# A change to a kernel

A Trainium2 kernel in Tile. Each change is traced through the code before it is run; then its result is given, and at the end why.

## The inputs

From the reference program:

~~~python
kernel_name = 'mk_conv_preact_d4_conv_nchw96_7231a2'
~~~

The reference program's inputs, by name, type and shape:

~~~text
x: float32 [4, 96, 64, 64]
L0_conv_kv_w: float32 [192, 96]
L0_conv_q_w: float32 [96, 96]
L0_conv_lepe_w: float32 [96, 1, 5, 5]
L0_conv_lepe_b: float32 [96]
L0_conv_proj_w: float32 [96, 96]
L0_conv_proj_b: float32 [96]
L1_conv_in_proj_w: float32 [384, 96]
L1_conv_conv_w: float32 [192, 1, 3, 3]
L1_conv_conv_b: float32 [192]
L1_conv_x_proj_w: float32 [4, 38, 192]
L1_conv_dt_proj_w: float32 [4, 192, 6]
L1_conv_dt_proj_b: float32 [4, 192]
L1_conv_A_log: float32 [4, 192, 16]
L1_conv_Ds: float32 [4, 192]
L1_conv_ln_g: float32 [192]
L1_conv_ln_b: float32 [192]
L1_conv_c1_w: float32 [384, 192, 1, 1]
L1_conv_c1_b: float32 [384]
L1_conv_bn1_g: float32 [384]
L1_conv_bn1_b: float32 [384]
L1_conv_bn1_m: float32 [384]
L1_conv_bn1_v: float32 [384]
L1_conv_c2_w: float32 [384, 1, 3, 3]
L1_conv_c2_b: float32 [384]
L1_conv_bn2_g: float32 [384]
L1_conv_bn2_b: float32 [384]
L1_conv_bn2_m: float32 [384]
L1_conv_bn2_v: float32 [384]
L1_conv_c3_w: float32 [96, 384, 1, 1]
L1_conv_c3_b: float32 [96]
L1_conv_se1_w: float32 [48, 96]
L1_conv_se1_b: float32 [48]
L1_conv_se2_w: float32 [96, 48]
L1_conv_se2_b: float32 [96]
L2_conv_kernel: float32 [96, 96, 3, 3]
L3_conv_conv1_w: float32 [96, 96, 1, 1]
L3_conv_conv1_b: float32 [96]
L3_conv_bn_g: float32 [96]
L3_conv_bn_b: float32 [96]
L3_conv_lin_w: float32 [96, 96]
L3_conv_lin_b: float32 [96]
L3_conv_dw1_w: float32 [96, 1, 3, 3]
L3_conv_dw1_b: float32 [96]
L3_conv_dw2_w: float32 [96, 1, 3, 3]
L3_conv_dw2_b: float32 [96]
L3_conv_ag1_w: float32 [48, 96, 1, 1]
L3_conv_ag1_b: float32 [48]
L3_conv_ag2_w: float32 [96, 48, 1, 1]
L3_conv_ag2_b: float32 [96]
L3_conv_ln_g: float32 [96]
L3_conv_ln_b: float32 [96]
L3_conv_sq1_w: float32 [24, 48, 1, 1]
L3_conv_sq2_w: float32 [24, 48, 1, 1]
L3_conv_gwc_w: float32 [96, 12, 3, 3]
L3_conv_gwc_b: float32 [96]
L3_conv_pwc1_w: float32 [96, 24, 1, 1]
L3_conv_pwc2_w: float32 [72, 24, 1, 1]
L3_conv_fin_w: float32 [96, 96]
L3_conv_fin_b: float32 [96]
L3_conv_ss_in_w: float32 [384, 96]
L3_conv_ss_conv_w: float32 [192, 1, 3, 3]
L3_conv_ss_conv_b: float32 [192]
L3_conv_ss_xproj_w: float32 [4, 38, 192]
L3_conv_ss_dt_w: float32 [4, 192, 6]
L3_conv_ss_dt_b: float32 [4, 192]
L3_conv_ss_Alog: float32 [768, 16]
L3_conv_ss_D: float32 [768]
L3_conv_ss_outn_g: float32 [192]
L3_conv_ss_outn_b: float32 [192]
L3_conv_ss_out_w: float32 [96, 192]
~~~

## The kernel

This version passes the check below. Parts that the changes do not touch are left out, as marked.

~~~python
from contextlib import ExitStack
import numpy as np
import concourse.bass as bass
import concourse.tile as tile
from concourse import mybir
from concourse._compat import with_exitstack
F32 = mybir.dt.float32
BF16 = mybir.dt.bfloat16
AF = mybir.ActivationFunctionType
ALU = mybir.AluOpType
AX = mybir.AxisListType
PSUM = bass.MemoryType.PSUM
DRAM = bass.MemoryType.DRAM
B, C, H, W = 4, 96, 64, 64
L = H * W
E = 2 * C
R, N = 6, 16
HEADS, HD = 3, 32
M = (H // 2) * (W // 2)
PADW = 66
PADN = PADW * PADW
LEPE = 68 * 68
BIG = LEPE + L
CH = 1024
NCH = L // CH
PCH = 512
DTROW = {"l1_": 0, "l3_": 32}
DT0 = {"l1_": 0, "l3_": 2 * N}
BC0 = {"l1_": R, "l3_": 0}
# ... lines 30 to 36 stand in the diff
EXP_SAFE = 60.0
ALWAYS = ("l1_xp", "l3_xp", "dtw", "l1_alog")
def _weights(i):
    def halves(w):
        return w.reshape(2, 96, *w.shape[1:]).swapaxes(0, 1)
    def rows(w):
        out = np.zeros((96, *w.shape[1:]), np.float32)
        out[: w.shape[0]] = w
        return out
    def col(w):
        return w.reshape(-1, 1)
    p = {}
    kv = i["L0_conv_kv_w"].reshape(HEADS, 2, HD, C)
    p["l0_k"] = kv[:, 0].reshape(C, C).T
    p["l0_v"] = kv[:, 1].reshape(C, C).T
    p["l0_q"] = i["L0_conv_q_w"].T
    for k in ("l0_k", "l0_q"):
        p[k + "4"] = np.concatenate([p[k], p[k][:, -HD:]], axis=1)
    p["l0_lepe"] = i["L0_conv_lepe_w"].reshape(C, 25)
    p["l0_lepe_b"] = col(i["L0_conv_lepe_b"])
    p["l0_proj"] = i["L0_conv_proj_w"].T
    p["l0_proj_b"] = col(i["L0_conv_proj_b"])
    def scan(tag, in_w, conv_w, conv_b, xp, dtw, dtb, alog, d):
        p[tag + "in"] = in_w.T
        p[tag + "conv"] = halves(conv_w.reshape(E, 9))
        p[tag + "conv_b"] = halves(conv_b)
        o = np.roll(np.arange(R + 2 * N), DT0[tag])
        p[tag + "xp"] = halves(xp[:, o].transpose(2, 0, 1))
        p.setdefault("dtw", np.zeros((96, 4, E), np.float32))
# ... lines 66 to 100 left out
    sq = np.zeros((96, 2, 24), np.float32)
# ... lines 102 to 112 left out
    y2[:24, 72:] = np.eye(24, dtype=np.float32)
# ... lines 114 to 116 left out
def _constants(i):
    c = {}
    c["ident"] = np.eye(128, dtype=np.float32)
    g = np.zeros((128, 96), np.float32)
# ... lines 121 to 123 left out
    c["ones"] = np.ones((128, 96), np.float32)
    c["mean1"] = np.full((128, 96), 1.0 / 96.0, np.float32)
    c["mean2"] = np.full((128, 96), 1.0 / 192.0, np.float32)
    s = np.zeros((128, 184), np.float32)
    s[np.arange(128), 88 + np.arange(128) % 8] = 1.0
    c["addn"] = s
# ... lines 130 to 142 stand in the diff
    s = np.zeros((128, 4, N, 8), np.float32)
    for r in range(96):
        s[r, r % 32 // 8, :, r % 8] = 1.0
    c["spread"] = s.reshape(128, 4, 128)
    return c
def _layout(parts):
    at, n = {}, 0
    for k, v in parts.items():
        m = int(np.prod(v.shape[1:]))
        at[k] = (n, m, v.shape[1:])
        n += m
    return at
def _view(t, slot, rows=None):
    n, m, shape = slot
    v = t[: rows or t.shape[0], n : n + m]
    if len(shape) == 1:
# ... lines 159 to 177 left out
def general(ctx: ExitStack, tc: tile.TileContext, x, wts, cst, out, wat, cat):
    nc = tc.nc
    keep = ctx.enter_context(tc.tile_pool(name="keep", bufs=1))
    small = ctx.enter_context(tc.tile_pool(name="small", bufs=2))
    ps = ctx.enter_context(tc.tile_pool(name="ps", bufs=2, space=PSUM))
    X = keep.tile([96, L], F32, name="X")
    X1 = keep.tile([96, L], F32, name="X1")
    U = keep.tile([96, BIG], F32, name="U")
    Y = keep.tile([96, BIG], F32, name="Y")
# ... lines 187 to 189 left out
    sel = keep.tile([96, 2 * N], BF16, name="sel")
# ... lines 191 to 195 left out
    def wv(name, rows=None):
        return _view(wt, wat[name], rows)
    ident, group, ones, mean1, mean2 = (_view(ct, cat[k]) for k in ("ident", "group", "ones", "mean1", "mean2"))
    for j, v in enumerate((GN_EPS, -float(np.log(PHI_EPS)), 1.0)):
        nc.gpsimd.memset(cols[:, j : j + 1], v)
    eps, logeps, one = (cols[:, j : j + 1] for j in range(3))
# ... lines 202 to 219 left out
        return ps.tile([128, PCH], F32, tag="one", name="one")
    def img(t):
        return t.rearrange("p (a b) -> p a b", b=W)
    def mm(o, lhsT, rhs, first=True, last=True):
        nc.tensor.matmul(o, lhsT=lhsT, rhs=rhs, start=first, stop=last)
# ... lines 225 to 284 left out
    def diagonals(pool, w, taps):
        d = pool.tile([96, taps, 96], F32, tag="diag", name="diag")
        nc.gpsimd.tensor_tensor(
            d,
            ident[:96, :96].unsqueeze(1).to_broadcast([96, taps, 96]),
            w.unsqueeze(2).to_broadcast([96, taps, 96]),
            ALU.mult,
        )
        return d
    def conv(o, weight, src, j, k=3, more=()):
        n = k * k
        for t in range(n):
            rhs = src[:, 8 * j + t // k : 8 * j + t // k + 8, t % k : t % k + W]
            mm(o, weight[:, t, :], rhs, t == 0, t == n - 1 and not more)
        for m, (lhsT, rhs) in enumerate(more):
            mm(o, lhsT, rhs, False, m == len(more) - 1)
    def layer_norm(pool, parts, mean, gains):
# ... lines 302 to 305 left out
        for h, v in enumerate(parts):
            nc.vector.tensor_sub(v, v, p1[:96])
            sq = pool.tile([96, PCH], F32, tag="ln_sq", name="ln_sq")
# ... lines 309 to 314 left out
    def layer0():
        group_norm(img(X1))
        with tc.tile_pool(name="l0", bufs=1) as l0:
            vpad = U[:, :LEPE].rearrange("p (a b) -> p a b", b=68)
            keys = [U[:33, LEPE : LEPE + L], Y[:33, PADN : PADN + L]]
            feat = Y[:, :L]
            samp = l0.tile([96, 34, 34], F32, name="samp")
            dist = l0.tile([96, 34, 34], F32, name="dist")
# ... lines 323 to 327 left out
            with tc.tile_pool(name="l0a", bufs=2) as l0a:
# ... lines 329 to 334 left out
                vT = l0a.tile([128, L // 128, HEADS, 64], F32, name="vT", bufs=1)
# ... lines 336 to 356 left out
                    top = l0a.tile([128, 8, 4], F32, tag="top", name="top")
# ... lines 358 to 379 left out
                        ex = l0a.tile([128, M], F32, tag="ex", name="ex")
# ... lines 381 to 385 left out
                    rs = l0a.tile([32, M], F32, tag="rs", name="rs", bufs=1)
# ... lines 387 to 392 left out
            with tc.tile_pool(name="l0b", bufs=2) as l0b:
# ... lines 394 to 396 left out
                        lg = l0b.tile([96, 9, M], F32, name="lg", bufs=1)
                        for k in range(9):
                            pr = l0b.tile([96, 32, 32], F32, tag="pr", name="pr")
# ... lines 400 to 422 left out
            with tc.tile_pool(name="l0c", bufs=1) as l0c:
# ... lines 424 to 434 left out
    def in_conv(tag, src):
        with tc.tile_pool(name=tag + "conv", bufs=2) as pool:
# ... lines 437 to 449 left out
    def scan(tag, kinds, gated):
        A = decay[tag]
# ... lines 452 to 454 left out
        with tc.tile_pool(name=tag + "scan", bufs=2) as pool, tc.tile_pool(name=tag + "state", bufs=1) as state:
# ... lines 456 to 464 left out
            def project(k, c):
                kind, j0 = kinds[k], c * CH
                bc = big()
                for e in range(2):
                    for h in range(2):
                        mm(bc[:96, bass.ts(e, PCH)], rows3[:, h, k, :],
                           _order(u(h), kind, j0 + e * PCH, PCH), h == 0, h == 1)
                parts = pool.tile([96, CH], BF16, tag="parts", name="parts")
                mid = pool.tile([96, CH], BF16, tag="mid", name="mid", bufs=1)
                rest = pool.tile([96, CH], F32, tag="t", name="rest", bufs=1)
                nc.scalar.copy(parts, bc[:96])
                nc.vector.tensor_sub(rest, bc[:96], parts)
                nc.scalar.copy(mid, rest)
                nc.scalar.copy(parts[32:64], mid[32:64])
                nc.vector.tensor_sub(parts[64:96], rest[64:96], mid[64:96])
                dt = big()
                for e in range(2):
                    for h in range(2):
                        mm(dt[:R, bass.ts(e, PCH)], wv(tag + "xp")[:, h, k, DT0[tag] : DT0[tag] + R],
                           _order(u(h), kind, j0 + e * PCH, PCH), h == 0, h == 1)
                dts = pool.tile([d0 + R, CH], F32, tag="dts", name="dts", bufs=1)
                nc.scalar.copy(dts[d0:], dt[:R])
                chunk[k, c] = parts, dts
# ... lines 488 to 499 left out
                S = pool.tile([96, CH], F32, tag="S", name="S")
# ... lines 501 to 588 left out
    def layer1():
# ... lines 590 to 594 left out
        with tc.tile_pool(name="l1p", bufs=2) as pool:
# ... lines 596 to 604 left out
        with tc.tile_pool(name="l1q", bufs=2) as pool:
# ... lines 606 to 622 left out
            sums = pool.tile([96, 8], F32, name="sums", bufs=1)
            for j in range(8):
# ... lines 625 to 633 left out
                nc.scalar.activation(t3[:, bass.ts(j, PCH)], p[:96], AF.Identity, bias=wv("l1_c3_b"),
                                     accum_out=sums[:, j : j + 1])
# ... lines 636 to 648 left out
    def layer2():
        pad = upad(0)
# ... lines 651 to 668 left out
    def depthwise_silu(name, pad, dst):
        with tc.tile_pool(name=name, bufs=1) as pool:
            dg = diagonals(pool, wv(f"l3_{name}_w"), 9)
# ... lines 672 to 675 left out
    def layer3(b):
        tag = "l3_"
        group_norm(img(u(0)))
        with tc.tile_pool(name="stem", bufs=2) as pool:
# ... lines 680 to 683 left out
        with tc.tile_pool(name="l3p", bufs=2) as pool:
# ... lines 685 to 729 left out
            for j in range(8):
# ... lines 731 to 734 left out
                nc.scalar.activation(u(0)[:, js], p[:96], AF.Identity, bias=wv("l3_gwc_b"),
                                     accum_out=sums[:, 0, j : j + 1])
# ... lines 737 to 777 left out
def streams(ctx: ExitStack, tc: tile.TileContext, x, wts, cst, out, wat, cat, flag):
    nc = tc.nc
    keep = ctx.enter_context(tc.tile_pool(name="keep", bufs=1))
    small = ctx.enter_context(tc.tile_pool(name="small", bufs=2))
    ps = ctx.enter_context(tc.tile_pool(name="ps", bufs=2, space=PSUM))
    dram = ctx.enter_context(tc.tile_pool(name="dram", bufs=1, space=DRAM))
    sp = ctx.enter_context(tc.tile_pool(name="sp", bufs=2))
# ... lines 785 to 790 left out
    def wv(name, rows=None):
        return _view(wt, wat[name], rows)
    def cv(name):
        return _view(ct, cat[name])
    def staged(pool, *names):
        got = {}
        for k in names:
            n, m, _ = wat[k]
            t = pool.tile([96, m], F32, name=k, bufs=1)
            nc.sync.dma_start(out=t, in_=wts[:, n : n + m])
            got[k] = _view(t, (0, m, wat[k][2]))
        return got
    ident, group, ones = cv("ident"), cv("group"), cv("ones")
    mean = {1: cv("mean1"), 2: cv("mean2")}
    addn = cv("addn")
    for j, v in enumerate((GN_EPS, 1.0, -1.0)):
        nc.gpsimd.memset(cols[:, j : j + 1], v)
    eps, one, minus = (cols[:, j : j + 1] for j in range(3))
    spread = keep.tile([96, 4, 128], BF16, name="spread")
    with tc.tile_pool(name="spr", bufs=1) as T:
# ... lines 811 to 817 stand in the diff
    def mm(o, lhsT, rhs, first=True, last=True):
        nc.tensor.matmul(o, lhsT=lhsT, rhs=rhs, start=first, stop=last)
    solo = [True]
    spare = []
    def bank():
        if solo[0]:
            if not spare:
                t = ps.tile([128, CH], F32, tag="bx", name="bx")
                spare.extend((t[:, PCH:], t[:, :PCH]))
            return spare.pop()
        return ps.tile([128, PCH], F32, tag="one", name="one")
    def held():
        return ps.tile([128, PCH], F32, tag="one", name="held")
    def border(pad, k):
        n = pad.shape[1]
        for s in (pad[:, 0:k, :], pad[:, n - k : n, :], pad[:, k : n - k, 0:k], pad[:, k : n - k, n - k : n]):
# ... lines 834 to 863 left out
    for tag in ("l1_", "l3_"):
        decay[tag] = keep.tile([128, 4, E // 8], F32, name=tag + "decay")
        src = cv(tag + "alogn")
        if tag == "l3_":
            nc.scalar.activation(decay[tag], src, AF.Exp)
            src = decay[tag]
# ... lines 870 to 879 left out
    def group_norm(src, dst):
        st = small.tile([96, 8, 6], F32, name="gn_st")
        for j in range(8):
            nc.vector.bn_stats(st[:, j, :], src[:, bass.ts(j, PCH)])
        mv = small.tile([96, 2], F32, name="gn_mv")
        nc.vector.bn_aggr(mv, st.rearrange("p a b -> p (a b)"))
        p1 = bank()
        mm(p1[:96, 0:1], group[:96], mv[:, 0:1])
        g = small.tile([96, 2], F32, name="gn_g")
        nc.vector.tensor_copy(g[:, 0:1], p1[:96, 0:1])
        d = small.tile([96, 1], F32, name="gn_d")
        nc.vector.tensor_sub(d, mv[:, 0:1], g[:, 0:1])
        v = small.tile([96, 1], F32, name="gn_v")
        nc.vector.scalar_tensor_tensor(out=v, in0=d, scalar=d, in1=mv[:, 1:2], op0=ALU.mult, op1=ALU.add)
        p2 = bank()
        mm(p2[:96, 0:1], group[:96], v)
        inv_std(g[:, 1:2], p2[:96, 0:1])
# ... lines 897 to 903 stand in the diff
            ident[:96, :96].unsqueeze(1).to_broadcast([96, taps, 96]),
            w.unsqueeze(2).to_broadcast([96, taps, 96]),
            ALU.mult,
        )
        return d
    def conv(o, weight, src, j, k=3, more=()):
        n = k * k
        for t in range(n):
            rhs = src[:, 8 * j + t // k : 8 * j + t // k + 8, t % k : t % k + W]
# ... lines 913 to 918 stand in the diff
        pad = pool.tile([96, PADW, PADW], F32, name="upad", bufs=1)
        border(pad, 1)
        for h in range(2):
            for j in range(8):
                p = bank()
# ... lines 924 to 939 stand in the diff
    def layer_norm(pool, V, n, gains, each):
        acc = held()
        for j in range(8):
            js = bass.ts(j, PCH)
            p1 = bank()
            for h in range(n):
                mm(p1[:96], mean[n][:96], V[:, h, js], h == 0, h == n - 1)
            for h in range(n):
                nc.vector.tensor_sub(V[:, h, js], V[:, h, js], p1[:96])
                sq = pool.tile([96, PCH], F32, name="ln_sq", bufs=2)
                nc.scalar.activation(sq, V[:, h, js], AF.Square)
                mm(acc[:8], cv("means")[:96, n - 1, 7 - j : 15 - j], sq, j == 0 and h == 0, j == 7 and h == n - 1)
# ... lines 952 to 954 left out
        for j in range(8):
            js = bass.ts(j, PCH)
            p = bank()
            mm(p[:96], ident[:8, j : j + 1].to_broadcast([8, 96]), r)
            for h in range(n):
                nc.vector.scalar_tensor_tensor(out=V[:, h, js], in0=V[:, h, js], scalar=gains[:, h : h + 1],
                                               in1=p[:96], op0=ALU.mult, op1=ALU.mult)
            each(j)
            yield 1 + n
    def attention(b, xn, samp, dist):
        with tc.tile_pool(name="l0a", bufs=2) as pool:
            w = staged(pool, "l0_k4", "l0_q4", "l0_v")
            kk = pool.tile([128, L], F32, name="kk", bufs=1)
            qq = pool.tile([128, M], F32, name="qq", bufs=1)
            vT = pool.tile([128, L // 128, HEADS, 64], F32, name="vT", bufs=1)
            top = pool.tile([128, 2, 8], F32, name="top", bufs=1)
            nc.gpsimd.memset(vT[:, :, :, 32:64], 1.0)
            for n in range(0, L // 128, 4):
                p = bank()
                for m in range(4):
                    mm(p[:, 96 * m : 96 * m + 96], xn[:, bass.ts(n + m, 128)], w["l0_v"])
                nc.scalar.copy(vT[:, n : n + 4, :, 0:32], p[:, :384].rearrange("p (m h d) -> p m h d", m=4, d=HD))
                yield 2
            def project(dst, lhsT, rhs, m, j):
                p = bank()
                mm(p, lhsT, rhs)
                nc.scalar.copy(dst[:, bass.ts(j, PCH)], p)
                sq = pool.tile([128, PCH], F32, name="sq")
                nc.scalar.activation(sq, dst[:, bass.ts(j, PCH)], AF.Square)
                q = bank()
                mm(q, cv("heads"), sq)
                nc.vector.tensor_reduce(top[:, m, j : j + 1], q, AX.X, ALU.max)
            for j in range(8):
                project(kk, w["l0_k4"], xn[:, bass.ts(j, PCH)], 0, j)
                yield 2
            for j in range(2):
                project(qq, w["l0_q4"], samp[:, 1 + 16 * j : 17 + 16 * j, 1:33], 1, j)
                yield 2
            two = small.tile([128, 2], F32, name="two")
            nc.vector.tensor_reduce(two[:, 0:1], top[:, 0, :], AX.X, ALU.max)
# ... lines 995 to 1070 stand in the diff
            for j in range(4):
                nc.sync.dma_start(out=xn[:, bass.ts(j, CH)], in_=x[b][:, bass.ts(j, CH)])
            group_norm(xn, img(xn))
            yield 8
            with tc.tile_pool(name="p1d", bufs=1) as D:
                samp = D.tile([96, 34, 34], F32, name="samp")
                dist = D.tile([96, 34, 34], F32, name="dist")
                for t in (samp, dist):
                    border(t, 1)
                with tc.tile_pool(name="p1t", bufs=2) as T:
                    xv = xn.rearrange("p (i r j s) -> p i r j s", r=2, j=W // 2, s=2)
                    t0 = T.tile([96, 32, 32], F32, tag="t", name="t0")
                    t1 = T.tile([96, 32, 32], F32, tag="t", name="t1")
                    nc.vector.tensor_add(t0, xv[:, :, 0, :, 0], xv[:, :, 0, :, 1])
                    nc.vector.tensor_add(t1, xv[:, :, 1, :, 0], xv[:, :, 1, :, 1])
                    nc.vector.tensor_add(t0, t0, t1)
                    nc.vector.tensor_scalar(samp[:, 1:33, 1:33], t0, 0.25, None, ALU.mult)
                yield 2
                yield from attention(b, xn, samp, dist)
                with tc.tile_pool(name="p1f", bufs=1) as FP:
                    feat = FP.tile([96, L], F32, name="feat")
                    yield from neighbours(b, xn, samp, dist, feat)
                    with tc.tile_pool(name="l0c", bufs=1) as pool:
                        w = staged(pool, "l0_v", "l0_proj")
                        vpad = pool.tile([96, 68, 68], F32, name="vpad")
                        border(vpad, 2)
                        for j in range(8):
                            p = bank()
# ... lines 1099 to 1114 stand in the diff
                                                           in1=xn[:, js], op0=ALU.add, op1=ALU.add)
                            nc.sync.dma_start(out=res1[b][:, js], in_=xn[:, js])
                            yield 1
            group_norm(xn, img(xn))
            for j in range(4):
                nc.sync.dma_start(out=gate1[b][:, bass.ts(j, CH)], in_=xn[:, bass.ts(j, CH)])
            yield 8
            with tc.tile_pool(name="p1i", bufs=1) as pool:
                w = staged(pool, "l1_in")["l1_in"]
                yield from in_conv(pool, "l1_", b, w, xn)
    def directions(pool, b):
        V = pool.tile([96, 2, L], F32, name="V", bufs=1)
        with tc.tile_pool(name="dirs", bufs=1) as T:
            for h in range(2):
                t = T.tile([96, W, H], F32, name="yc")
# ... lines 1130 to 1138 left out
    def second(b):
        with tc.tile_pool(name="p2x", bufs=1) as PX:
            V = yield from directions(PX, b)
            with tc.tile_pool(name="p2n", bufs=2) as pool:
                wz = staged(pool, "l1_in")["l1_in"]
                def gate(j):
# ... lines 1145 to 1147 left out
                    for h in range(2):
                        p = bank()
                        mm(p[:96], wz[:, E + 96 * h : E + 96 * h + 96], xz)
                        nc.vector.scalar_tensor_tensor(out=V[:, h, js], in0=V[:, h, js],
                                                       scalar=wv("l1_ln_b")[:, h : h + 1], in1=p[:96],
                                                       op0=ALU.add, op1=ALU.mult)
# ... lines 1154 to 1160 stand in the diff
                    nc.gpsimd.memset(t[:, :, :, PADW - 1 : PADW], 0.0)
                nc.gpsimd.memset(band[0][:, :, 0, :], 0.0)
                sums = pool.tile([96, 8], F32, name="sums", bufs=1)
                for j in range(9):
                    here, last = band[j % 2], band[(j - 1) % 2]
                    if j < 8:
                        for q in range(4):
                            p = bank()
                            for h in range(2):
                                mm(p[:96], w["l1_c1"][:, h, bass.ts(q, 96)], V[:, h, bass.ts(j, PCH)], h == 0, h == 1)
                            nc.scalar.activation(here[:, q, 1:9, 1 : 1 + W], img(p[:96]), AF.Relu,
                                                 bias=bn1[1][:, q : q + 1], scale=bn1[0][:, q : q + 1])
                            yield 2
                    if j == 0:
                        nc.scalar.copy(band[1][:, :, 0, :], here[:, :, 8, :])
                        continue
                    if j < 8:
                        nc.scalar.copy(last[:, :, 9, :], here[:, :, 1, :])
                    else:
                        nc.gpsimd.memset(last[:, :, 9, :], 0.0)
# ... lines 1181 to 1190 stand in the diff
                    nc.scalar.activation(V[:, 0, bass.ts(j - 1, PCH)], p[:96], AF.Identity, bias=wv("l1_c3_b"),
                                         accum_out=sums[:, j - 1 : j])
                    if j < 8:
                        nc.scalar.copy(last[:, :, 0, :], here[:, :, 8, :])
                    yield 4
                s = small.tile([96, 1], F32, name="se_s")
                nc.vector.tensor_reduce(s, sums, AX.X, ALU.add)
                nc.vector.tensor_scalar(s, s, 1.0 / L, None, ALU.mult)
                p = bank()
                mm(p[:48, 0:1], wv("l1_se1"), s)
                s1 = small.tile([48, 1], F32, name="se_1")
                nc.scalar.activation(s1, p[:48, 0:1], AF.Relu, bias=wv("l1_se1_b", 48))
                p = bank()
                mm(p[:96, 0:1], w["l1_se2"][:48], s1)
                s2 = small.tile([96, 1], F32, name="se_2")
# ... lines 1206 to 1216 left out
        with tc.tile_pool(name="p2r", bufs=1) as R2:
            hp = R2.tile([96, PADW, PADW], F32, name="hp")
            border(hp, 1)
            with tc.tile_pool(name="p2b", bufs=2) as pool:
                X = pool.tile([96, L], F32, name="X", bufs=1)
                for j in range(4):
                    nc.sync.dma_start(out=X[:, bass.ts(j, CH)], in_=res1[b][:, bass.ts(j, CH)])
                pad = pool.tile([96, PADW, PADW], F32, name="pad2", bufs=1)
# ... lines 1225 to 1228 left out
                for j in range(8):
                    js = bass.ts(j, PCH)
                    p = bank()
                    conv(p[:96], w["l2_k"], pad, j)
# ... lines 1233 to 1235 left out
                group_norm(X, img(X))
                yield 8
                for j in range(8):
                    js = bass.ts(j, PCH)
                    p = bank()
                    mm(p[:96], w["l3_c1"], X[:, js])
                    r = pool.tile([96, PCH], F32, name="r")
                    nc.scalar.activation(r, p[:96], AF.Relu, bias=bn3[1], scale=bn3[0])
                    q = bank()
                    mm(q[:96], w["l3_lin"], r)
                    nc.scalar.activation(inner(hp, j), img(q[:96]), AF.Identity, bias=wv("l3_lin_b"))
# ... lines 1247 to 1260 stand in the diff
                    nc.scalar.activation(g1, p[:48], AF.Relu, bias=wv("l3_ag1_b", 48))
                    q = bank()
                    mm(q[:96], w["l3_ag2"][:48], g1)
                    g2 = pool.tile([96, PCH], F32, name="g2")
                    nc.scalar.activation(g2, q[:96], AF.Sigmoid, bias=wv("l3_ag2_b"))
                    nc.vector.tensor_mul(x2, x2, g2)
# ... lines 1267 to 1281 stand in the diff
            V = yield from directions(PX, b)
            yield from finish(PX, b, V)
    def finish(PX, b, V):
        with tc.tile_pool(name="p3", bufs=2) as pool:
            w = staged(pool, "l3_in", "l3_out")
            def gate(j):
# ... lines 1288 to 1290 left out
                for h in range(2):
                    p = bank()
# ... lines 1293 to 1322 left out
            for j in range(8):
# ... lines 1324 to 1326 left out
                nc.scalar.activation(V[:, 0, js], p[:96], AF.Identity, bias=wv("l3_gwc_b"),
                                     accum_out=sums[:, 0, j : j + 1])
# ... lines 1329 to 1371 left out
    sums = keep.tile([96, 2, NCH], F32, name="sums")
# ... lines 1373 to 1380 left out
    def project(g):
        s, b, tag, k, axis, back, c, _ = groups[g]
        src = u_row if axis == "r" else u_col
        us = []
        for h in range(2):
            t = sp.tile([96, CH], F32, name="us", bufs=3)
            nc.sync.dma_start(out=t, in_=src[h][b][:, natural(c, back)])
            us.append(t)
        pr = sp.tile([R + 2 * N, CH], F32, name="pr", bufs=1)
        for e in range(2):
            p = ps.tile([128, PCH], F32, tag="one", name="one")
            for h in range(2):
                mm(p[: R + 2 * N], wv(tag + "xp")[:, h, k, :], time(us[h], back, e * PCH, PCH), h == 0, h == 1)
            nc.scalar.copy(pr[:, bass.ts(e, PCH)], p[: R + 2 * N])
        rows = dram.tile([R + 2 * N, CH], F32, name="rows", bufs=2)
        nc.sync.dma_start(out=rows, in_=pr)
        bc = sp.tile([128, 2, CH], F32, name="bc", bufs=2)
        for m in range(2):
            n0 = BC0[tag] + m * N
            nc.sync.dma_start(out=bc[:, m, :], in_=rows[n0 : n0 + N, :].unsqueeze(1).to_broadcast([N, 8, CH]))
        low[g] = low[g + 1] = us, pr, bc
    def prepare(g):
        s, b, tag, k, axis, back, c, h = groups[g]
# ... lines 1404 to 1406 left out
        us, pr, bc = low.pop(g)
# ... lines 1408 to 1411 left out
            p = ps.tile([128, PCH], F32, tag="one", name="one")
# ... lines 1413 to 1416 left out
        nc.scalar.activation(t, t, AF.Exp, scale=-1.0)
# ... lines 1418 to 1436 left out
        parts = sp.tile([96, 3, CH], BF16, name="parts", bufs=2)
# ... lines 1438 to 1453 left out
    def drive(i):
        g, m = divmod(i, NG)
        s, b, tag, k, axis, back, c, h = groups[g]
        parts, _, bc, _ = ready[g]
# ... lines 1458 to 1462 left out
        nc.scalar.activation(a, a, AF.Exp, scale=decay[tag][:, k, NG * h + m : NG * h + m + 1])
        live[i].append(bx)
    def collect(i):
        g, m = divmod(i, NG)
        s, b, tag, k, axis, back, c, h = groups[g]
# ... lines 1468 to 1478 left out
        dst = (y_row if axis == "r" else y_col)[h][b][:, natural(c, back)]
# ... lines 1480 to 1493 left out
    def unit(i, total):
        g, m = divmod(i, NG)
        s, b, tag, k, axis, back, c, h = groups[g]
# ... lines 1497 to 1510 left out
    for _ in first(0):
# ... lines 1512 to 1514 left out
    per = total // len(SCANS)
    for _ in prepare(0):
# ... lines 1517 to 1522 left out
    for i in range(total):
        s, at = divmod(i, per)
# ... lines 1525 to 1536 left out
        if at == per - 2 * NG:
            for gen, _ in work:
                for _ in gen:
# ... lines 1540 to 1544 left out
        if m == NG - 4:
            for _ in prep:
                pass
        unit(i, total)
    for i in range(total - BEHIND, total):
        collect(i)
    solo[0] = True
# ... lines 1552 to 1558 stand in the diff
    mm(p[0:1, :128], m, ident)
    w = small.tile([1, 2], F32, name="worst_2")
    nc.vector.tensor_reduce(w[:, 0:1], p[0:1, :128], AX.X, ALU.max)
    nc.vector.tensor_scalar(w[:, 1:2], w[:, 0:1], 1.0, None, ALU.is_gt)
    nc.vector.tensor_copy(flag, w[:, 1:2])
def arrays(ins):
    parts, consts = _weights(ins), _constants(ins)
    return {
        "in_x": np.ascontiguousarray(ins["x"].reshape(B, C, L)),
        "in_w": np.concatenate([v.reshape(96, -1) for v in parts.values()], axis=1),
        "in_c": np.concatenate([v.reshape(128, -1) for v in consts.values()], axis=1),
    }
def kernel(**inputs):
    import concourse.bacc as bacc
    from concourse.bass_utils import run_bass_kernel_spmd
    ins = {k: np.asarray(v) for k, v in inputs.items()}
# ... lines 1575 to 1579 left out
    with tile.TileContext(nc) as tc:
        with tc.tile_pool(name="flag", bufs=1) as pool:
# ... lines 1582 to 1588 left out
~~~

## The check

Each version is built for the chip and then run in the instruction-level simulator with its race detector on. The run must end, and the outputs must be finite and agree with the reference within bounds. A version can fail by a data race, a semaphore race, a deadlock, NaN or inf, wrong values, a read of memory that it has not written, or a refusal by the build. The simulator fills memory that was never written with NaN and refuses most reads of bytes that still belong to an earlier tile. Tile gives a tile its slot at its first write; tiles of one tag take their slots in the order in which the code first writes them, while other ready work may be reordered; a deadlock over slots is found when the kernel is built.

## Change 1, to the kernel above

~~~diff
--- before.py
+++ after.py
@@ -30,7 +30,7 @@
 SCANS = (("l1_", 0), ("l1_", 1), ("l3_", 0), ("l3_", 1), ("l1_", 2), ("l1_", 3), ("l3_", 2), ("l3_", 3))
 BESIDE = ((("first", 1),), (("second", 0),), (("second", 1),), (("first", 2), ("third", 0)),
           (("first", 3), ("third", 1)), (("second", 2),), (("second", 3),), (("third", 2),))
-COST = {"first": 945, "second": 816, "third": 218}
+COST = {"first": 570, "second": 620, "third": 218}
 GN_EPS = 1e-5
 PHI_EPS = 1e-12
 PHI_SAFE = 10.0
@@ -130,13 +130,9 @@
     s = np.zeros((128, 2, 15), np.float32)
     s[:, 0, 7], s[:, 1, 7] = 1.0 / 96.0, 1.0 / 192.0
     c["means"] = s
-    s = np.zeros((128, 35), np.float32)
-    s[:, 17] = 1.0
-    c["pick"] = s
-    s = np.zeros((128, 18), np.float32)
-    s[:9, :9] = s[9:18, 9:] = 1.0
-    c["nine"] = s
-    c["fold"] = np.tile(np.eye(32, dtype=np.float32), (4, 1))
+    s = np.arange(34)[:, None] - np.arange(W)[None, :] // 2
+    s = np.tile((s >= 0) & (s <= 2), (3, 2)).astype(np.float32)
+    c["near"] = np.concatenate([s, np.zeros((26, 128), np.float32)])
     c["heads"] = np.kron(np.eye(4, dtype=np.float32), np.ones((32, 32), np.float32))
     for tag, w in (("l1_", i["L1_conv_A_log"]), ("l3_", i["L3_conv_ss_Alog"])):
         c[tag + "alogn"] = w.reshape(4, E // 8, 8, N).transpose(3, 2, 0, 1).reshape(128, 4, E // 8)
@@ -811,7 +807,7 @@
         t = T.tile([96, 4, 128], F32, name="t")
         nc.scalar.dma_start(out=t, in_=cst[:96, cat["spread"][0] :].rearrange("p (a b) -> p a b", b=128))
         nc.vector.tensor_copy(spread, t)
-    worst = keep.tile([128, B, 16], F32, name="worst")
+    worst = keep.tile([128, B, 20], F32, name="worst")
     nc.gpsimd.memset(worst, 0.0)
     def img(t):
         return t.rearrange("p (a b) -> p a b", b=W)
@@ -897,7 +893,9 @@
         for j in range(4):
             nc.vector.tensor_scalar(dst[:, 16 * j : 16 * j + 16, :], img(src)[:, 16 * j : 16 * j + 16, :],
                                     g[:, 0:1], g[:, 1:2], ALU.subtract, ALU.mult)
-    def diagonals(pool, w, taps, name="diag"):
+    def diagonals(pool, w, name="diag"):
+        taps = (w.shape[1] + 1) // 2
+        w = w[:, :taps]
         d = pool.tile([96, taps, 96], F32, tag=name, name=name, bufs=1)
         nc.gpsimd.tensor_tensor(
             d,
@@ -913,6 +911,17 @@
             mm(o, weight[:, t, :], rhs, t == 0, t == n - 1 and not more)
         for m, (lhsT, rhs) in enumerate(more):
             mm(o, lhsT, rhs, False, m == len(more) - 1)
+    def depthwise(p, diag, w, src, j, k=3):
+        n = diag.shape[1]
+        for t in range(n):
+            rhs = src[:, 8 * j + t // k : 8 * j + t // k + 8, t % k : t % k + W]
+            mm(p, diag[:, t, :], rhs, t == 0, t == n - 1)
+        yield n
+        for t in range(n, k * k):
+            nc.vector.scalar_tensor_tensor(
+                out=img(p), in0=src[:, 8 * j + t // k : 8 * j + t // k + 8, t % k : t % k + W],
+                scalar=w[:, t : t + 1], in1=img(p), op0=ALU.mult, op1=ALU.add)
+        yield 1
     def inner(pad, j):
         return pad[:, 1 + 8 * j : 9 + 8 * j, 1 : 1 + W]
     def in_conv(pool, tag, b, w, src):
@@ -924,16 +933,17 @@
                 mm(p[:96], w[:, bass.ts(h, 96)], src[:, bass.ts(j, PCH)])
                 nc.scalar.copy(inner(pad, j), img(p[:96]))
                 yield 1
-            dg = diagonals(pool, wv(tag + "conv")[:, h, :], 9)
+            dw = wv(tag + "conv")[:, h, :]
+            dg = diagonals(pool, dw)
             uc = pool.tile([96, W, H], F32, name="uc", bufs=1)
             for j in range(8):
                 p = bank()
-                conv(p[:96], dg, pad, j)
+                yield from depthwise(p[:96], dg, dw, pad, j)
                 ur = pool.tile([96, PCH], F32, name="ur", bufs=2)
                 nc.scalar.activation(ur, p[:96], AF.Silu, bias=wv(tag + "conv_b")[:, h : h + 1])
                 nc.sync.dma_start(out=u_row[h][b][:, bass.ts(j, PCH)], in_=ur)
                 nc.scalar.copy(uc[:, :, 8 * j : 8 * j + 8], ur.rearrange("p (a b) -> p b a", b=W))
-                yield 8
+                yield 1
             for j in range(4):
                 nc.sync.dma_start(out=u_col[h][b][:, bass.ts(j, CH)],
                                   in_=uc.rearrange("p a b -> p (a b)")[:, bass.ts(j, CH)])
@@ -995,76 +1005,60 @@
             nc.vector.tensor_reduce(two[:, 1:2], top[:, 1, 0:2], AX.X, ALU.max)
             nc.vector.scalar_tensor_tensor(out=worst[:, b, 8:9], in0=two[:, 0:1], scalar=1.0 / HD / EXP_SAFE**2,
                                            in1=two[:, 1:2], op0=ALU.mult, op1=ALU.mult)
-            for pair in (((0, 0), (1, 0)), ((0, 1), (1, 1)), ((2, 0), (3, 1))):
+            Q = M // 4
+            for pair in [((0, e), (1, e)) for e in range(4)] + [((2, 0), (3, 1)), ((2, 2), (3, 3))]:
                 av = held()
                 for n in range(L // 128):
+                    p = bank()
+                    ex = pool.tile([128, 2, Q], F32, name="ex", bufs=4)
                     for s, (r, e) in enumerate(pair):
                         rows = slice(32 * r, 32 * r + 32)
-                        p = bank()
-                        mm(p, kk[rows, bass.ts(n, 128)], qq[rows, bass.ts(e, PCH)])
-                        ex = pool.tile([128, PCH], F32, name="ex", bufs=4)
-                        nc.scalar.activation(ex, p, AF.Exp, scale=HD**-0.5)
-                        mm(av[64 * s : 64 * s + 64], vT[:, n, min(r, 2), :], ex, n == 0, n == L // 128 - 1)
-                    yield 4
-                rs = pool.tile([128, PCH], F32, name="rs", bufs=1)
+                        mm(p[:, bass.ts(s, Q)], kk[rows, bass.ts(n, 128)], qq[rows, bass.ts(e, Q)])
+                    nc.scalar.activation(ex.rearrange("p a b -> p (a b)"), p, AF.Exp, scale=HD**-0.5)
+                    for s, (r, e) in enumerate(pair):
+                        mm(av[64 * s : 64 * s + 64, :Q], vT[:, n, min(r, 2), :], ex[:, s, :], n == 0, n == L // 128 - 1)
+                    yield 1.5
+                rs = pool.tile([128, Q], F32, name="rs", bufs=1)
                 for s, (r, e) in enumerate(pair):
                     h = min(r, 2)
-                    nc.vector.reciprocal(rs[64 * s : 64 * s + 32], av[64 * s + 32 : 64 * s + 64])
+                    nc.vector.reciprocal(rs[64 * s : 64 * s + 32], av[64 * s + 32 : 64 * s + 64, :Q])
                     nc.vector.tensor_mul(
-                        dist[bass.ts(h, HD), 1 + 16 * e : 17 + 16 * e, 1:33],
-                        av[64 * s : 64 * s + 32].rearrange("p (a b) -> p a b", b=32),
+                        dist[bass.ts(h, HD), 1 + 8 * e : 9 + 8 * e, 1:33],
+                        av[64 * s : 64 * s + 32, :Q].rearrange("p (a b) -> p a b", b=32),
                         rs[64 * s : 64 * s + 32].rearrange("p (a b) -> p a b", b=32),
                     )
                 yield 1
     def neighbours(b, xn, samp, dist, feat):
         with tc.tile_pool(name="l0b", bufs=2) as pool:
-            xv = xn.rearrange("p (i r j s) -> p i r j s", r=2, j=W // 2, s=2)
-            fv = feat.rearrange("p (i r j s) -> p i r j s", r=2, j=W // 2, s=2)
-            sel = pool.tile([96, 18, 96], BF16, name="sel", bufs=1)
-            nc.gpsimd.tensor_copy(sel, cv("fold")[:96, :18].unsqueeze(2).to_broadcast([96, 18, 96]))
-            parts = [pool.tile([96, PCH], BF16, name=f"parts{m}", bufs=1) for m in range(2)]
-            for t in parts:
-                nc.gpsimd.memset(t, 0.0)
-            for r in range(2):
-                for e in range(2):
-                    ie = slice(16 * e, 16 * e + 16)
-                    lg = held()
-                    for i in range(18):
-                        s, k = i // 9, i % 9
-                        pr = pool.tile([96, 16, 32], F32, name="pr", bufs=3)
-                        nc.gpsimd.tensor_mul(pr, xv[:, ie, r, :, s],
-                                             samp[:, 16 * e + k // 3 : 16 * e + k // 3 + 16, k % 3 : k % 3 + 32])
-                        mm(lg[:18], cv("pick")[:96, 17 - i : 35 - i], pr.rearrange("p a b -> p (a b)"), i == 0, i == 17)
-                        yield 1
-                    rs = pool.tile([18, PCH], F32, name="rs9", bufs=1)
-                    nc.scalar.activation(rs, lg[:18], AF.Abs)
-                    nc.vector.tensor_reduce(worst[:18, b, 12 + 2 * r + e : 13 + 2 * r + e], rs, AX.X, ALU.max)
-                    ex = pool.tile([18, PCH], F32, name="ex9", bufs=1)
-                    nc.scalar.activation(ex, lg[:18], AF.Exp, scale=C**-0.5)
-                    p = bank()
-                    mm(p[:18], cv("nine")[:18], ex)
-                    nc.vector.reciprocal(rs, p[:18])
-                    nc.vector.tensor_mul(ex, ex, rs)
-                    pt = parts[e]
-                    mid = pool.tile([18, PCH], BF16, name="mid9", bufs=1)
-                    nc.scalar.copy(pt[:18], ex)
-                    nc.vector.tensor_sub(ex, ex, pt[:18])
-                    nc.scalar.copy(mid, ex)
-                    nc.scalar.copy(pt[32:50], mid)
-                    nc.vector.tensor_sub(pt[64:82], ex, mid)
-                    yield 3
-                    for s in range(2):
-                        fs = held()
-                        for k in range(9):
-                            p = bank()
-                            mm(p[:96], sel[:, 9 * s + k, :], pt)
-                            pd = pool.tile([96, PCH], F32, name="pd", bufs=2)
-                            nc.vector.tensor_mul(
-                                pd.rearrange("p (a b) -> p a b", b=32), p[:96].rearrange("p (a b) -> p a b", b=32),
-                                dist[:, 16 * e + k // 3 : 16 * e + k // 3 + 16, k % 3 : k % 3 + 32])
-                            mm(fs[:96], ident[:96, :96], pd, k == 0, k == 8)
-                            yield 1
-                        nc.scalar.copy(fv[:, ie, r, :, s], fs[:96].rearrange("p (a b) -> p a b", b=32))
+            dT = pool.tile([102, 32, 96], F32, name="dT", bufs=1)
+            for i in range(0, 32, 4):
+                p = bank()
+                for m in range(4):
+                    mm(p[:102, bass.ts(m, 96)], dist[:, i + m : i + m + 3, :].rearrange("p a b -> p (a b)"),
+                       ident[:96, :96])
+                nc.scalar.copy(dT[:, i : i + 4, :], p[:102, :384].rearrange("p (a b) -> p a b", b=96))
+                yield 1
+            for j in range(8):
+                p = bank()
+                for m in range(4):
+                    i = 4 * j + m
+                    mm(p[:102, bass.ts(m, 128)], samp[:, i : i + 3, :].rearrange("p a b -> p (a b)"),
+                       xn[:, bass.ts(i, 128)])
+                ex = pool.tile([102, 4, 128], F32, name="ex9")
+                flat = ex.rearrange("p a b -> p (a b)")
+                nc.scalar.activation(flat, p[:102], AF.Square, accum_out=worst[:102, b, 12 + j : 13 + j])
+                nc.scalar.activation(flat, p[:102], AF.Exp, scale=C**-0.5)
+                nc.gpsimd.tensor_tensor(ex, ex, cv("near")[:102].unsqueeze(1).to_broadcast([102, 4, 128]), ALU.mult)
+                yield 1
+                q = bank()
+                mm(q[:96], cv("ones")[:102], flat)
+                rs = pool.tile([96, PCH], F32, name="rs9", bufs=1)
+                nc.vector.reciprocal(rs, q[:96])
+                p = bank()
+                for m in range(4):
+                    mm(p[:96, bass.ts(m, 128)], dT[:, 4 * j + m, :], ex[:, m, :])
+                nc.vector.tensor_mul(feat[:, bass.ts(j, PCH)], p[:96], rs)
+                yield 2
     def first(b):
         with tc.tile_pool(name="p1", bufs=1) as P:
             xn = P.tile([96, L], F32, name="xn")
@@ -1099,16 +1093,16 @@
                             mm(p[:96], w["l0_v"], xn[:, bass.ts(j, PCH)])
                             nc.scalar.copy(vpad[:, 2 + 8 * j : 10 + 8 * j, 2 : 2 + W], img(p[:96]))
                             yield 1
-                        dg = diagonals(pool, wv("l0_lepe"), 25)
+                        dg = diagonals(pool, wv("l0_lepe"))
                         for j in range(4):
                             nc.sync.dma_start(out=xn[:, bass.ts(j, CH)], in_=x[b][:, bass.ts(j, CH)])
                         for j in range(8):
                             js = bass.ts(j, PCH)
                             p = bank()
-                            conv(p[:96], dg, vpad, j, 5)
+                            yield from depthwise(p[:96], dg, wv("l0_lepe"), vpad, j, 5)
                             nc.vector.scalar_tensor_tensor(out=feat[:, js], in0=p[:96], scalar=wv("l0_lepe_b"),
                                                            in1=feat[:, js], op0=ALU.add, op1=ALU.add)
-                            yield 22
+                            yield 1
                             q = bank()
                             mm(q[:96], w["l0_proj"], feat[:, js])
                             nc.vector.scalar_tensor_tensor(out=xn[:, js], in0=q[:96], scalar=wv("l0_proj_b"),
@@ -1154,7 +1148,7 @@
                 yield from layer_norm(pool, V, 2, wv("l1_ln_g"), gate)
             with tc.tile_pool(name="p2", bufs=2) as pool:
                 w = staged(pool, "l1_c1", "l1_c3", "l1_se2")
-                dg = [diagonals(pool, wv("l1_c2")[:, q, :], 9, f"dg{q}") for q in range(4)]
+                dg = [diagonals(pool, wv("l1_c2")[:, q, :], f"dg{q}") for q in range(4)]
                 band = [pool.tile([96, 4, 10, PADW], F32, name=f"band{m}", bufs=1) for m in range(2)]
                 for t in band:
                     nc.gpsimd.memset(t[:, :, :, 0:1], 0.0)
@@ -1181,10 +1175,10 @@
                     t2 = pool.tile([96, 4, PCH], F32, name="t2", bufs=1)
                     for q in range(4):
                         p = bank()
-                        conv(p[:96], dg[q], last[:, q], 0)
+                        yield from depthwise(p[:96], dg[q], wv("l1_c2")[:, q, :], last[:, q], 0)
                         nc.scalar.activation(t2[:, q, :], p[:96], AF.Relu,
                                              bias=bn2[1][:, q : q + 1], scale=bn2[0][:, q : q + 1])
-                        yield 8
+                        yield 1
                     p = bank()
                     for q in range(4):
                         mm(p[:96], w["l1_c3"][:, q, :], t2[:, q, :], q == 0, q == 3)
@@ -1247,14 +1241,14 @@
                     yield 2
             with tc.tile_pool(name="p2c", bufs=2) as pool:
                 w = staged(pool, "l3_ag2")
-                dg = diagonals(pool, wv("l3_dw2_w"), 9)
+                dg = diagonals(pool, wv("l3_dw2_w"))
                 for j in range(8):
                     js = bass.ts(j, PCH)
                     p = bank()
-                    conv(p[:96], dg, hp, j)
+                    yield from depthwise(p[:96], dg, wv("l3_dw2_w"), hp, j)
                     x2 = pool.tile([96, PCH], F32, name="x2")
                     nc.scalar.activation(x2, p[:96], AF.Silu, bias=wv("l3_dw2_b"))
-                    yield 8
+                    yield 1
                     p = bank()
                     mm(p[:48], wv("l3_ag1"), x2)
                     g1 = pool.tile([48, PCH], F32, name="g1")
@@ -1267,15 +1261,15 @@
                     nc.sync.dma_start(out=skip3[b][:, js], in_=x2)
                     yield 2
                 x1 = pool.tile([96, L], F32, name="x1", bufs=1)
-                dg = diagonals(pool, wv("l3_dw1_w"), 9)
+                dg = diagonals(pool, wv("l3_dw1_w"))
                 w = staged(pool, "l3_in")["l3_in"]
                 for j in range(8):
                     js = bass.ts(j, PCH)
                     p = bank()
-                    conv(p[:96], dg, hp, j)
+                    yield from depthwise(p[:96], dg, wv("l3_dw1_w"), hp, j)
                     nc.scalar.activation(x1[:, js], p[:96], AF.Silu, bias=wv("l3_dw1_b"))
                     nc.sync.dma_start(out=gate3[b][:, js], in_=x1[:, js])
-                    yield 8
+                    yield 1
                 yield from in_conv(pool, "l3_", b, w, x1)
     def third(b):
         with tc.tile_pool(name="p3x", bufs=1) as PX:
@@ -1552,7 +1546,7 @@
     spare.clear()
     for _ in third(SCANS[-1][1]):
         pass
-    nc.vector.tensor_scalar(worst[:, :, 12:], worst[:, :, 12:], C**-0.5 / EXP_SAFE, None, ALU.mult)
+    nc.vector.tensor_scalar(worst[:, :, 12:], worst[:, :, 12:], 1.0 / C / EXP_SAFE**2, None, ALU.mult)
     m = small.tile([128, 1], F32, name="worst_1")
     nc.vector.tensor_reduce(m, worst.rearrange("p a b -> p (a b)"), AX.X, ALU.max)
     p = bank()
~~~

### Trace

1. Hunks in order.
- `COST`: pacing numbers only.
- `_constants`: `pick`, `nine`, `fold` go; `near` comes, [128,128].
- `worst` widens from 16 to 20 columns.
- `diagonals`: `taps` becomes the first half, rounded up.
- `depthwise`: new generator; matmuls into `p`, then VectorE adds the other taps into the same `p`.
- `in_conv`: calls `depthwise`; yields change.
- `attention`: `Q = 256`; one `bank()` tile `p` per `n` takes two matmuls, one per `s`; `ex` is [128,2,256]; `av` (tag "one") uses `:Q`; six pairs.
- `neighbours`: rewritten with `dT` [102,32,96], `ex9`, `rs9`, `worst` columns 12 to 19.
- `first`, `second` (three places): `conv` replaced by `depthwise`.
- The final scale on `worst[:, :, 12:]` now suits squares.

2. `near`. `s` is 34×64; the tile (3,2) gives 102×128, and 26 zero rows make 128. `spread` stays last in the dict, so `cst[:96, cat["spread"][0] :]` still holds 512 columns. The removed names were read only in the old `neighbours` among the printed lines. The allocation of `ct` is left out.

3. Attention scores: which row tiles write which bank? The old code took `p = bank()` inside the `s` loop, one `p` per matmul. Now `p = bank()` stands above it, and the write is `mm(p[:, bass.ts(s, Q)], kk[rows, bass.ts(n, 128)], qq[rows, bass.ts(e, Q)])` with `rows = slice(32 * r, 32 * r + 32)`.
- Pair 0, n=0, s=0: operands at partitions 0-31, output columns 0-255, bytes 0-1023, partitions 0-127.
- s=1: operands at partitions 32-63, output columns 256-511, bytes 1024-2047, partitions 0-127.
- `p` is 512 fp32 wide, one 2 KiB bank. In solo mode it is half of a `bx` tile [128,1024], again one bank.
- Pair 4: rows 64-95 and 96-127. Pair 5, n=31: the same rows. Every trip has this shape.

The Trainium skill, "TensorE: Matmul & The Clock Gate", states that the row tile follows the operands' start partition and that K=32 matmuls in distinct row groups run at once, starting a few ns apart. So s=0 and s=1 are different row tiles of the same tiling mode, writing all four quadrants of one bank.

4. Does anything order the two matmuls? They are neighbours on the TensorE queue. Their operands come from `kk` and `qq`, both finished by `project` before the loop. The second matmul reads nothing the first writes, and its columns are disjoint. The `Exp` activation comes after both. Tile gives two TensorE instructions queue order only, which is not enough across row tiles writing one bank. The Trainium skill, "PSUM — Partial Sum Buffer", states that different row tiles must not access one bank at the same time, that software has to synchronise them, and that two such writes into one bank and quadrant raised the collision error at four or more columns; disjoint columns do not help. In-order start and finish of matmuls does not stop them overlapping in flight. The conflict is met at `first(0)`, pair 0, n=0, on every schedule.

5. Written-bits in that bank. Both matmuls carry `start=True`. The second clears the bits of the bank but leaves the data, and nothing accumulates there, so values would stand were the writes serialised.

6. `av`. s=0 writes partitions 0-63, s=1 writes 64-127, with K=128, so these are column tiles in different quadrants. Each `start` clears only its own quadrants. Coverage of `dist`: heads 0 and 1 get e=0..3; head 2 gets e=0,1,2,3 through r=2,3,2,3, with `l0_k4` repeating the last head at rows 96-127. Rows `1 + 8 * e : 9 + 8 * e` span 1 to 32; 8×32 = 256 = Q. All written.

7. `depthwise` arithmetic. k=3: `taps` = 5, matmuls t=0..4, VectorE t=5..8. k=5: 13 matmuls, t=13..24 on VectorE. `w` passed in is the full weight, so `w[:, t : t + 1]` is in range. The operation has one PSUM tensor input (`in1`), an SBUF `in0` and an SBUF pointer scalar, both from partition 0, and writes fp32 to PSUM, which is legal. No matmul follows into `p`, so the bits play no part. For k=5, j=7, t=24: rows 60-67, columns 4-67 of `vpad` [96,68,68], inside. For `band`, t=8: rows 2-9 of 10. Tile orders TensorE, VectorE and ScalarE on the one tile.

8. Is a slot held across a yield? `p` of tag "one" (bufs=2) now stays live over `yield n` and `yield 1`. Meanwhile the scan's `project` and `prepare` take tag "one" tiles. Slots are given in write order; a later tile waits for a release whose readers are written later in the program but may be scheduled earlier. `layer_norm` and `attention` hold one such slot over many yields in the old code. The driver lines 1525 to 1536 and 1540 to 1544 are left out, so a slot deadlock at build is possible and not shown.

9. `neighbours`, first loop. `dist[:, i + m : i + m + 3, :]` has full rows, 102 contiguous columns; i+m=31 reads rows 31-33. Border and interior are written. Output `p[:102, 96 m...]` gives the transpose; K=96 from partition 0 for all four matmuls, one row tile. `dT` takes 32×96×4 = 12 KiB per partition, against `sel`, `pr`, `pd`, `parts` removed; growth is small.

10. Second loop. `xn[:, ts(i,128)]` is image rows 2i and 2i+1, both of coarse row i; `samp` rows i..i+2 are its padded neighbours. The mask keeps padded column c with 0 ≤ c − x//2 ≤ 2, nine entries per pixel, as before. Unmasked scores are exponentiated too; after group norm and the scale 96^-0.5 they should stay finite. `cv("ones")[:102]` is [102,96], giving the sum on 96 partitions. `tensor_mul(feat, p[:96], rs)` has one PSUM input. j=0..7 covers `feat`. `Square` writes `flat`, then `Exp` overwrites it from `p`; Tile tracks that. `worst` columns 12..19 fit, and partitions 102-127 keep the memset zero. The sum of 512 squares times 1/(96·3600) bounds the largest score; exceeding 1 would only raise `flag` and select the other path, whose lines are partly left out. All matmuls here start at partition 0.

11. Weighing. Steps 5 to 7, 9 and 10 close on indices and operand rules. Step 8 leaves a possible build deadlock that the printed lines do not establish. Step 4 is certain on every schedule: two K=32 matmuls from row tiles 0 and 32 write one PSUM bank back to back with nothing between them, in the first attention loop. The forecast is a PSUM bank conflict reported as a data race.

Verdict before the run: it fails with a data race (chance of passing: 10 in 100).

### Result

The version failed with a data race.

~~~text
PsumBankConflict: PSUM bank conflict (core 0): PE WRITE(bx_360) and the earlier PE WRITE(bx_360) both use PSUM bank 2, partitions 0-31, and nothing orders them: the earlier instruction is PE instruction #54 and engine PE is only synchronized with PE instructions through #52. PSUM collision: two Tensor Engine matmuls from different row tiles (stationary operands at SBUF partitions 0 and 32, tiling mode 32x128) write the same PSUM bank quadrant (partitions 0-127 and 0-127) without ordering. The PE array runs different row tiles of one tiling mode concurrently; on trn2 this is NRT error 1004 (PSUM_COLLISION) at 4 or more fp32 columns per matmul and silently wrong sums at 1-2 columns.
Prior Instruction I-362 :  PE Matmult wait:S[DVE_49]>=51 out=[dt.float32@bx_360_set:[[1024, 128], [1, 256]]] in=[dt.float32@qq_237_set:[[1024, 32], [1, 256]], dt.float32@kk_236_set:[[4096, 32], [1, 128]]] start_tensor_calc=True stop_tensor_calc=True tile_size=(32, 128) tile_position=(0, 0) 
Current Instruction I-363 :  PE Matmult out=[dt.float32@bx_360_set+256:[[1024, 128], [1, 256]]] in=[dt.float32@qq_237_set+32768:[[1024, 32], [1, 256]], dt.float32@kk_236_set+131072:[[4096, 32], [1, 128]]] start_tensor_calc=True stop_tensor_calc=True tile_size=(32, 128) tile_position=(32, 0)  update:S[PE_49]+=2
~~~

## Trying a fix

Steps 3 and 4 found this fault: I-362 and I-363 are pair 0, n=0, from rows 0 and 32, writing bx_360 columns 0-255 and 256-511 of bank 2. Pairing two quarters of one head keeps both in one row tile and keeps the single `Exp` over the bank.

~~~diff
--- before.py
+++ after.py
@@ -1007,5 +1007,5 @@
                                            in1=two[:, 1:2], op0=ALU.mult, op1=ALU.mult)
             Q = M // 4
-            for pair in [((0, e), (1, e)) for e in range(4)] + [((2, 0), (3, 1)), ((2, 2), (3, 3))]:
+            for pair in [((r, e), (r, e + 1)) for r in range(3) for e in (0, 2)]:
                 av = held()
                 for n in range(L // 128):
~~~

Both score matmuls of a trip now start at one of partitions 0, 32 or 64, so queue order suffices for their shared bank. A later row tile reaches that bank only after `Exp` has read it. Six pairs still cover three heads by four quarters, and no tile grows. What remains is a fault hidden behind this one: the fractional yield, or the left-out driver lines. Chance of passing: 83 in 100.

The patched version passed the check.

The run confirms the pairing, untested on a chip: both score matmuls share a row tile, so queue order suffices. This cures the fault and keeps one `Exp` per bank. Given up is the possible overlap of two row tiles within a trip; the score loop no longer reads rows 96-127 of `kk` and `qq`. The feared slots and fractional yield, guesses at left-out driver lines, did not fail. The printed code shows no other place to mend.

## Why change 1 failed

The rule comes from the message and from the Trainium skill, "PSUM — Partial Sum Buffer": different row tiles of one tiling mode run concurrently and must not write the same bank and quadrant unsynchronised. In the original kernel, `p = bank()` inside the `s` loop gave each of a trip's two score matmuls its own bank in solo mode, as in `first(0)`.

A chip would be harmed too: at 256 columns per matmul, both sources give error 1004 (not run on a chip).

The trace in hindsight. Steps 3 and 4 decided it. Step 9's "growth is small" is wrong in direction: the tiles of pool `l0b` take 20,864 bytes per partition before the change and 18,432 after, so the pool shrinks. Step 8 rested on left-out driver lines; its possible slot deadlock is settled, since such a deadlock is found at build and both the failing and the patched version were built and ran. Step 10's "should stay finite" was a guess; the patched version keeps `neighbours` and gave finite outputs in the simulator.

To carry over. When a change packs several matmul outputs into one PSUM tile, check the start partition of each matmul's operands: small-K matmuls of one tiling mode from different row tiles that write the same bank and quadrant can collide even at disjoint columns unless the second is made to wait for the first, and queue order does not separate them.
